# A change to a kernel

A Trainium2 kernel in raw Bass. Each change is traced through the code before it is run; then its result is given, and at the end why.

## The inputs

The reference program's inputs, by name, type and shape:

~~~text
x: float32 [128, 32, 128]
ctx_1024: float32 [128, 257, 128]
mask_BxSxS2_ik1: int32 [128, 32, 257]
L0_xattn_Wq: float32 [128, 128]
L0_xattn_bq: float32 [128]
L0_xattn_Wk: float32 [128, 128]
L0_xattn_bk: float32 [128]
L0_xattn_Wv: float32 [128, 128]
L0_xattn_bv: float32 [128]
L0_xattn_Wo: float32 [128, 128]
L0_xattn_bo: float32 [128]
L0_attn_w_q: float32 [128, 128]
L0_attn_w_k: float32 [128, 32]
L0_attn_w_v: float32 [128, 32]
L0_attn_w_o: float32 [128, 128]
L0_ffn_Wg: float32 [128, 8]
L0_ffn_W1: float32 [8, 128, 256]
L0_ffn_W2: float32 [8, 256, 128]
~~~

## The kernel

This version passes the check below. Parts that the changes do not touch are left out, as marked.

~~~python
from contextlib import ExitStack
import itertools
import numpy as np
import concourse.bass as bass
from concourse import mybir
F32 = mybir.dt.float32
I32 = mybir.dt.int32
F32R = mybir.dt.float32r
BF16 = mybir.dt.bfloat16
ALU = mybir.AluOpType
ACT = mybir.ActivationFunctionType
AX_X = mybir.AxisListType.X
P = 128
HD = 8
NG = 4
SQ = 32
# ... lines 17 to 54 left out
def perceiver_block(nc, x, ctx_in, mask, Wq, bq, Wk, bk, Wv, bv, Wo, bo,
# ... lines 56 to 60 left out
    NT = T // P
# ... lines 62 to 72 left out
    with ExitStack() as ctx:
        def sb(name, shape, dt=F32):
            return ctx.enter_context(nc.sbuf_tensor(name, shape, dt))
        def sem(name):
            return ctx.enter_context(nc.semaphore(name))
        banks01 = [ctx.enter_context(nc.psum_tensor(f"bank{i}", [P, 512], F32)) for i in range(2)]
        EB = ctx.enter_context(nc.psum_tensor("energy", [P, NG, 512], F32))
        banks67 = [ctx.enter_context(nc.psum_tensor(f"bank{i}", [P, 512], F32)) for i in (6, 7)]
        psum = [banks01[0][:, :], banks01[1][:, :]] + [EB[:, k, :] for k in range(NG)] \
# ... lines 82 to 101 left out
        sw_k = sb("sw_k", [P, NG * HD])
        sw_v = sb("sw_v", [P, NG * HD])
        sw_vg = sb("sw_vg", [P, NG, NG * HD])
# ... lines 105 to 107 left out
        X = sb("X", [P, NT, P])
# ... lines 109 to 115 left out
        STAT = sb("STAT", [P, NT, BT, 2, NG])
# ... lines 117 to 123 left out
        KB = sb("KB", [P, 4, BT, NG, SQ])
# ... lines 125 to 134 left out
        def sbc(name, shape, dt=F32):
            return cross.enter_context(nc.sbuf_tensor(name, shape, dt))
        KLT = sbc("KLT", [P, NB])
        KLB = sbc("KLB", [P, NB, 16])
        DIFF = sbc("DIFF", [P, 2, 4, NT, NG])
        MIN = sbc("MIN", [P, 4, NT, NG])
        TOTAL = sbc("TOTAL", [P, 4, NT, NG])
        COEF = sbc("COEF", [P, 2, NT, 4 * NG])
# ... lines 143 to 151 left out
        PR = sbc("PR", [P, BT, NG, KEYS])
        PT = sbc("PT", [P, 2, 2, NG, KEYS])
# ... lines 154 to 163 left out
        SX = sb("SX", [P, 4, 16, SQ])
        smx = sb("smx", [P, 4, 16])
# ... lines 166 to 178 left out
        def kilobyte(k):
            return QT[:, k * F:(k + 1) * F] if k < 16 else OT[:, (k - 16) * F:(k - 15) * F] if k < 32 else \
                (KB, QD, SX, SP)[(k - 32) // 8][:, (k % 8) // 2][
# ... lines 182 to 203 left out
        OTP = SX
# ... lines 205 to 230 left out
        KEPT = [[OT[:, e * 512:(e + 1) * 512] for e in range(E)],
                [(KB if e < 4 else QD)[:, e % 4, :, :, :].rearrange("p b h q -> p (b h q)") for e in range(E)],
                [(SX if e < 4 else SP)[:, e % 4, :, :].rearrange("p b k -> p (b k)") for e in range(E)]]
# ... lines 234 to 316 left out
        a_s = sem("a_s")
        a_mx = sem("a_mx")
# ... lines 319 to 388 left out
        def pipeline(eng, stages, n, width, lags):
            def step(t, j):
                for lag, body in stages:
                    if not isinstance(t, int) or 0 <= t - lag < n:
                        body(t - lag, (j - lag) % width)
            fill = width * ((lags + width - 1) // width + 1)
            for t in range(fill):
                step(t, t % width)
            if n // width - 1 > fill // width:
                with eng.Fori(fill // width, n // width - 1) as i:
                    for j in range(width):
                        step(i * width + j, j)
            for t in range(max(fill, n - width), n + lags):
                step(t, t % width)
# ... lines 403 to 412 left out
        N_S = 16 * (len(small_s) + 1 + NG)
        @block.sync
        def _(sp):
# ... lines 416 to 439 left out
            for g in range(NG):
                sp.dma_start(sw_o[g * 32:(g + 1) * 32, :],
                             w_o.rearrange("(k g d) c -> g k d c", k=NG, g=4)[g]).then_inc(ld_s, 16)
# ... lines 443 to 485 left out
        def _(act):
# ... lines 487 to 530 left out
            def exponents(i, r, g):
                p, k, t = pair(i, r)
                act.wait_ge(dve_min, 4 * p + (g + 1))
                for e in range(2):
                    b = 2 * (k % 2) + e
                    nc.scalar.activation(PR[:, b, g, :], EB[:, g, e * KEYS:(e + 1) * KEYS], ACT.Exp,
                                         bias=STAT[:, bass.ds(t, 1), b, 1, g:g + 1].rearrange("p a g -> p (a g)"),
                                         scale=-1.0,
                                         accum_out=STAT[:, bass.ds(t, 1), b, 0, g:g + 1]
                                         .rearrange("p a g -> p (a g)")).then_inc(act_exp, 1)
            def step(i, r):
                p, k, t = pair(i, r)
                start = isinstance(p, int)
                if not (start and not 1 <= p < NP - 1):
                    evac_k(i, r + 1)
                if not (start and p < 1):
                    evac_values(i, r)
                for g in range(NG):
                    exponents(i, r, g)
            evac_x(NT // 4 - 1, 1)
            evac_q(NT // 4 - 2, 0)
            evac_k(0, 0)
            evac_q(NT // 4 - 1, 1)
            evac_values(0, 0)
            evac_k(0, 1)
            act.wait_ge(vl_ok, 1)
            act.dma_start(v_last, VL[:, :]).then_inc(st_vl, 16)
            step_range(act, step)
            act.wait_ge(m_diff, 4)
            nc.scalar.activation(DIFF[:, :, :, :, :], DIFF[:, :, :, :, :], ACT.Exp).then_inc(m_exp, 1)
            def spread(u, j):
                if u % 2 == 0:
                    act.wait_ge(m_coef, u + 1)
                wait_reuse(act, pe_ra, u - 1)
                nc.scalar.activation(SPREAD[:, j, :, :].rearrange("p i (h d) -> p (i h) d", d=HD),
                                     COEF[:, 0, 4 * u:4 * u + 4, :].rearrange("p i (h a) -> p (i h) a", a=1)
                                     .broadcast_to([P, 64, HD]), ACT.Copy).then_inc(act_spread, 1)
            def evac_inverse(u, j):
                act.wait_ge(pe_ra, u + 1)
                wait_reuse(act, pool_t1, u - 1)
                nc.scalar.activation(RTO[:, j, :], psum[6 + j][:, :], ACT.Copy).then_inc(act_r, 1)
            for u in range(NT // 4 + 1):
                if u < NT // 4:
                    spread(u, u % 2)
                if u:
                    evac_inverse(u - 1, (u - 1) % 2)
            act.wait_ge(ld_ffn, 32)
            nc.scalar.activation(W1H[:, :, :], w1_s[:, :, :], ACT.Copy).then_inc(w1_h, 1)
            act.wait_ge(n1_std, 1)
            nc.scalar.activation(std[:, :], std[:, :], ACT.Sqrt).then_inc(n1_rstd, 1)
            nc.scalar.activation(warm[:, :], warm[:, :], ACT.Exp)
            def centre(t, j):
                wait_reuse(act, a_tr, t - 3)
                nc.scalar.activation(xn[:, 0, j, :], X[:, bass.ds(t, 1), :].rearrange("p a c -> p (a c)"), ACT.Identity,
                                     bias=shift[:, bass.ds(t, 1)], scale=rstd[:, bass.ds(t, 1)]).then_inc(a_xn, 1)
            def evac_xv(t, j):
                if static(t) and t == 0:
                    act.wait_ge(a_tr, 1)
                else:
                    act.wait_ge(a_v, t)
                wait_reuse(act, a_o, t - 4)
                parts = slice(0, 1) if static(t) and t == 0 else slice(0, 2)
                nc.scalar.activation(XV[:, j, parts, :],
                                     psum[0][:, 0:2 * P].rearrange("p (a c) -> p a c", a=2)[:, parts, :], ACT.Copy)\
                    .then_inc(a_xt, 1)
            def evac_last_values(t, j):
                if static(t) and t == NT - 1:
                    act.wait_ge(a_v, NT)
                    act.wait_ge(a_o, NT - 4)
                    nc.scalar.activation(XV[:, NT % 4, 1, :], psum[0][:, P:2 * P], ACT.Copy).then_inc(a_xt, 1)
            def exp_scores(t, j):
                act.wait_ge(a_sx, t + 1)
                nc.scalar.activation(SX[:, j, :, :], SX[:, j, :, :], ACT.Exp, scale=SCALE).then_inc(a_ex, 1)
            def evac_probs(t, j):
                act.wait_ge(a_pt, t + 1)
                wait_reuse(act, a_o, t - 3)
                nc.scalar.activation(SP[:, j, :, :].rearrange("p b k -> p (b k)"), psum[6][:, :],
                                     ACT.Copy).then_inc(a_sp, 1)
            def evac_o(t, j):
                act.wait_ge(a_o, t + 1)
                wait_reuse(act, a_wo, t - 3)
# ... lines 612 to 619 stand in the diff
                act.wait_ge(r_tr, u + 1)
                wait_reuse(act, r_lg, u - 1)
                wait_reuse(act, r_xl, min(u - 1, LATE))
                nc.scalar.activation(xg[:, h, :], psum[h][:, :], ACT.Copy).then_inc(r_xt, 1)
                if u < LATE:
                    nc.scalar.activation(XH[:, u * 512:(u + 1) * 512], psum[h][:, :], ACT.Copy).then_inc(r_xh, 1)
            for u in range(NT // 4):
                evac_router(u, u % 2)
            act.wait_ge(t_act, 1)
            nc.scalar.activation(PRB[:, :, :], PRB[:, :, :], ACT.Exp).then_inc(t_exp, 1)
            nc.scalar.activation(warm[:, :], warm[:, :], ACT.Gelu)
            def gelu(i, e):
                u = i * E + e
                for j in range(FC):
                    act.wait_ge(f_h, u * FC + (j + 1))
                    if j == 0 and not (isinstance(u, int) and u < 2):
                        act.wait_ge(f_y, u - 1)
                    nc.scalar.activation(HT[e % 2][j], psum[2 * (e % 2) + j][:, :], ACT.Gelu)\
                        .then_inc(f_g, 1)
            def keep(i, e):
                act.wait_ge(f_y, i * E + e + 1)
                nc.scalar.activation(KEPT[i][e], psum[4 + e % 2][:, :], ACT.Copy).then_inc(f_keep, 1)
            for u in range(LATE * E):
                gelu(u // E, u % E)
                if u:
                    keep((u - 1) // E, (u - 1) % E)
            keep(LATE - 1, E - 1)
            def evac_rows(t):
                act.wait_ge(s_t, t + 1)
                wait_reuse(act, s_h, t - 2)
                nc.scalar.activation(XST[:, t % 3, :], psum[6 + t % 2][:, 0:P], ACT.Copy).then_inc(s_xt, 1)
            def gelu_rows(t):
                act.wait_ge(s_h, t + 1)
                wait_reuse(act, s_y, t - 2)
                nc.scalar.activation(HST[:, t % 3, :], psum[t % 4][:, 0:F], ACT.Gelu).then_inc(s_g, 1)
            for t in range(SLOTS + 1):
                if t < SLOTS:
                    evac_rows(t)
                if t:
                    gelu_rows(t - 1)
        @block.gpsimd
        def _(pool):
            nc.gpsimd.memset(warm[:, :], 0.0).then_inc(warm_ok, 1)
            nc.gpsimd.memset(ones1[:, :], 1.0).then_inc(ones_ok, 1)
            nc.gpsimd.memset(zero_row[:, :], 0.0)
            nc.gpsimd.memset(fill[:, 0:ROW - 1], 0.0).then_inc(fill_ok, 1)
            nc.gpsimd.memset(fill[:, ROW - 1:ROW].bitcast(I32), NOWHERE).then_inc(fill_ok, 1)
            nc.gpsimd.memset(sw_vg[:, :, :], 0.0).then_inc(zero_ok, 1)
            def norm_queries(u, h):
                if u % 2 == 0:
                    pool.wait_ge(n0_inv, u // 2 + 1)
                wait_reuse(pool, n0_tr, u - 1)
                for j in (2, 3):
                    t = u * 4 + j
                    nc.gpsimd.tensor_scalar(xn[:, h, j, :], X[:, t, :], mv[:, t:t + 1, 0], rstd[:, t:t + 1],
                                            ALU.subtract, ALU.mult).then_inc(n0_xp, 1)
            def queries_by_head(t, k, first):
                if not first:
                    pool.wait_ge(pe_s, 2 * t - 2)
                nc.gpsimd.tensor_tensor(
                    QB[:, k, :, :, :],
                    QT[:, bass.ds(t * P, P)].rearrange("p (b a q) -> p b a q", b=BT, a=1).broadcast_to([P, BT, 4, SQ]),
                    headmask[:, :].rearrange("p (a h c) -> p a h c", a=1, c=1).broadcast_to([P, BT, 4, SQ]),
                    ALU.mult).then_inc(pool_q, 1)
            def masked_keys(k):
                nc.gpsimd.tensor_scalar(MZ[:, k, :, :], MK[:, k, :, :], 0.0, None, ALU.is_equal).then_inc(pool_m, 1)
            def keep_own(t, k):
                pool.wait_ge(ev_o, 2 * t + 2)
                own = OC[:, k, :].rearrange("p (b h q) -> p b h q", b=BT, h=4)
                nc.gpsimd.tensor_tensor(
                    own, own, headmask[:, :].rearrange("p (a h c) -> p a h c", a=1, c=1).broadcast_to([P, BT, 4, SQ]),
                    ALU.mult).then_inc(pool_c, 1)
                pool.wait_ge(pool_c, 2 * t + 1)
                nc.gpsimd.tensor_tensor(own[:, :, 0:2], own[:, :, 0:2], own[:, :, 2:4], ALU.add).then_inc(pool_c, 1)
                pool.wait_ge(pool_c, 2 * t + 2)
                nc.gpsimd.tensor_tensor(OT[:, bass.ds(t * P, P)].rearrange("p (b q) -> p b q", b=BT),
                                        own[:, :, 0], own[:, :, 1], ALU.add).then_inc(pool_o, 1)
            def tile(i, h, first):
                t = 2 * i + h
                for e in range(2):
# ... lines 700 to 729 left out
            qv = sw_q[:, :].rearrange("p (k g a f) -> p k g a f", k=NG, g=4, a=2)
            kv = sw_k[:, :].rearrange("p (k g a f) -> p k g a f", k=NG, g=1, a=2)
            for a in range(2):
                for w, s in ((0, a), (1, 1 - a)):
                    nc.gpsimd.tensor_copy(
                        wqk[:, w, :].rearrange("p (g k a f) -> p k g a f", k=NG, g=4, a=2)[:, :, :, a, :],
                        qv[:, :, :, s, :]).then_inc(wqk_ok, 1)
                    nc.gpsimd.tensor_copy(
                        wqk[:, 2 + w, :].rearrange("p (g k a f) -> p k g a f", k=NG, g=4, a=2)[:, :, :, a, :],
                        kv[:, :, :, s, :].broadcast_to([P, NG, 4, 4])).then_inc(wqk_ok, 1)
            for g in range(NG):
# ... lines 741 to 753 left out
            def coefficients(c):
                cs = slice(8 * c, 8 * c + 8)
                pool.wait_ge(m_inv, c + 1)
                for w in range(2):
                    nc.gpsimd.tensor_tensor(COEF[:, w, cs, :].rearrange("p i (g k) -> p k i g", g=NG),
# ... lines 759 to 783 left out
            def rotate(t, j):
                pool.wait_ge(a_tq, 2 * t + 2)
                wait_reuse(pool, a_s, t - 3)
                nc.gpsimd.tensor_tensor(QKR[:, j, :, :], TQ[:, j, 0::2, :], TQ[:, j, 1::2, :], ALU.add)\
                    .then_inc(a_qk, 1)
            def spread_keys(t, j):
                pool.wait_ge(a_qk, t + 1)
                nc.gpsimd.tensor_tensor(
                    KB[:, j, :, :, :],
                    QKR[:, j, 1, :].rearrange("p (b a q) -> p b a q", b=BT, a=1).broadcast_to([P, BT, NG, SQ]),
                    headmask[:, :].rearrange("p (a h c) -> p a h c", a=1, c=1).broadcast_to([P, BT, NG, SQ]),
                    ALU.mult).then_inc(a_kb, 1)
            def normalise_probs(t, j):
                pool.wait_ge(a_inv, t + 1)
                nc.gpsimd.tensor_tensor(
                    SX[:, j, :, :], SX[:, j, :, :],
                    sinv[:, j, :].rearrange("p (n a) -> p n a", a=1).broadcast_to([P, 16, SQ]),
                    ALU.mult).then_inc(a_pn, 1)
            pipeline(pool, [(2, rotate), (4, normalise_probs), (2, spread_keys)], NT, 4, 6)
# ... lines 803 to 828 left out
        def _(pe):
# ... lines 830 to 860 left out
            def energies(i, r):
# ... lines 862 to 864 left out
                for g in range(NG):
                    rows = slice(32 * g, 32 * g + 32)
                    mm(EB[:, g, :], SEL_Q[rows, :], MZ[rows, k, :, :].rearrange("p e k -> p (e k)"), stop=False)
# ... lines 868 to 870 left out
                for e in range(2):
                    for g in range(NG):
                        rows = slice(32 * g, 32 * g + 32)
                        cols = slice(e * KEYS, (e + 1) * KEYS)
                        last = mm(EB[:, g, cols],
# ... lines 876 to 889 left out
            def attend(i, r):
# ... lines 891 to 894 left out
                for e in range(2):
                    b = 2 * (k % 2) + e
                    for j in range(KC):
                        for g in range(NG):
# ... lines 899 to 951 left out
            for k in range(4):
                for b in range(BT):
                    last = mm(psum[2 + k][32 * b:32 * b + 32, 0:NT * 2 * NG],
# ... lines 955 to 987 left out
            pe.wait_ge(wqk_ok, 9 + NG)
# ... lines 989 to 1000 left out
            def self_values(t, j):
                wait_reuse(pe, a_xt, t + 1)
                for b in range(BT):
                    for g in range(NG):
# ... lines 1005 to 1011 left out
            def scores(t, j):
                for b in range(BT):
                    for h in range(4):
                        rows = slice(32 * h, 32 * h + 32)
                        last = mm(EB[32 * b:32 * b + 32, h, 0:P],
                                  QKR[rows, j, 0, b * SQ:(b + 1) * SQ],
                                  KB[rows, j, b, :, :].rearrange("p g k -> p (g k)"))
                last.then_inc(a_s, 1)
            def turn_probs(t, j):
                pe.wait_ge(a_pn, t + 1)
                wait_reuse(pe, a_sp, t)
                for b in range(BT):
                    last = tr(psum[6][:, b * P:(b + 1) * P],
                              SX[:, j, 4 * b:4 * b + 4, :].rearrange("p n k -> p (n k)"))
# ... lines 1026 to 1039 left out
            pipeline(pe, [(3, await_scores), (6, project_out), (3, scores), (1, project), (0, turn_x), (5, weigh_values),
# ... lines 1041 to 1161 left out
        def _(dve):
# ... lines 1163 to 1234 left out
            def key_minimum(i, r, g):
# ... lines 1236 to 1239 left out
                V.tensor_reduce(STAT[:, bass.ds(t, 1), b:b + 2, 1, g:g + 1].rearrange("p a b g -> p (a b g)"),
                                EB[:, g, :].rearrange("p (e k) -> p e k", e=2), AX_X, ALU.min).then_inc(dve_min, 1)
# ... lines 1242 to 1268 left out
                    key_minimum(i, r, 3)
                if later:
                    evac_turned(i, r - 1, 1)
                    evac_turned(i, r - 1, 3)
                if not (start and p + 3 >= NP):
                    turn_context(i, r + 3)
                if not last:
                    evac_turned(i, r, 0)
                    evac_turned(i, r, 2)
            dve.wait_ge(pe_vl, 1)
            V.tensor_copy(VL[:, :], psum[4][:, 0:P]).then_inc(vl_ok, 1)
            dve.wait_ge(pe_kl, 1)
            V.tensor_scalar(KLT[:, :], psum[5][:, 0:P], bias[:, 1:2], None, ALU.add).then_inc(klt_ok, 1)
            turn_context(0, 2)
            step_range(dve, step)
            step(NP // 4, 0)
            dve.wait_ge(pe_el, 1)
            dve.wait_ge(mlb_ok, 1)
            stat = EB[:, :, 0:NT * 2 * NG].rearrange("p k (i s g) -> p k i s g", i=NT, s=2)
            for k in range(4):
                V.tensor_tensor(ELAST[:, k, :, :],
                                psum[0].rearrange("p (i g k) -> p k i g", i=NT, g=NG)[:, k],
                                MLB[:, :].rearrange("p (i a) -> p i a", a=1).broadcast_to([P, NT, NG]),
                                ALU.add).then_inc(dve_c, 1)
            chain[0] += 4
            dve.wait_ge(dve_c, chain[0])
            dve.wait_ge(pe_stat, 1)
            for k in range(4):
                V.tensor_tensor(MIN[:, k, :, :], stat[:, k, :, 1, :], ELAST[:, k, :, :], ALU.min).then_inc(dve_c, 1)
            chain[0] += 4
            dve.wait_ge(dve_c, chain[0])
            V.tensor_tensor(ELAST, MIN[:, :, :, :], ELAST, ALU.subtract)
            for k in range(4):
                last = V.tensor_tensor(DIFF[:, 0, k, :, :], MIN[:, k, :, :], stat[:, k, :, 1, :], ALU.subtract)
                last.then_inc(m_diff, 1)
            evac_out(NP // 4, -1)
            dve.wait_ge(m_exp, 1)
            for k in range(4):
                V.tensor_tensor(TOTAL[:, k, :, :], DIFF[:, 0, k, :, :], stat[:, k, :, 0, :], ALU.mult)\
                    .then_inc(dve_c, 1)
            chain[0] += 4
            dve.wait_ge(dve_c, chain[0])
            link(V.tensor_tensor(TOTAL[:, :, :, :], TOTAL[:, :, :, :], DIFF[:, 1, :, :, :], ALU.add))
            def invert(c):
                part = TOTAL[:, :, 8 * c:8 * c + 8, :]
                V.reciprocal(part, part).then_inc(m_inv, 1)
            dve.wait_ge(x_biased, 1)
            def add_last(u, j):
                dve.wait_ge(pool_t1, u + 1)
                dve.wait_ge(pe_rb, u + 1)
                wait_reuse(dve, pe_x1, u - 1)
                V.tensor_tensor(OTP[:, 2 + j, :, :].rearrange("p n k -> p (n k)"),
                                OTP[:, j, :, :].rearrange("p n k -> p (n k)"), psum[j], ALU.add).then_inc(dve_otn, 1)
            def cross_residual(u, j):
                dve.wait_ge(pe_x1, u + 1)
                xi = X[:, 4 * u:4 * u + 4, :].rearrange("p i c -> p (i c)")
                V.tensor_tensor(xi, xi, psum[2 + j], ALU.add).then_inc(dve_x1, 1)
            def cross_statistics(u):
                dve.wait_ge(dve_x1, u + 1)
                for t in range(4 * u, 4 * u + 4):
                    V.bn_stats(stats[:, t, :], X[:, t, :]).then_inc(dve_st1, 1)
            invert(0)
            invert(1)
            for u in range(NT // 4 + 1):
                if u < NT // 4:
                    add_last(u, u % 2)
                if u in (0, 1):
                    invert(2 + u)
                if u:
                    cross_residual(u - 1, (u - 1) % 2)
                    cross_statistics(u - 1)
            dve.wait_ge(dve_st1, 2 * NT)
            moments(n1_std)
            inverse_root(n1_rstd, n1_shift)
            def rotary(t, j):
                dve.wait_ge(a_p, t + 1)
                wait_reuse(dve, a_qk, t - 3)
                for w in range(2):
                    V.tensor_tensor(
                        TQ[:, j, w::2, :].rearrange("p w (b s) -> p w b s", b=BT),
# ... lines 1349 to 1362 stand in the diff
                dve.wait_ge(a_ex, t + 1)
                V.tensor_reduce(ssum[:, j, :], SX[:, j, :, :], AX_X, ALU.add).then_inc(a_sum, 1)
            def invert_sums(t, j):
                dve.wait_ge(a_sum, t + 1)
                V.reciprocal(sinv[:, j, :], ssum[:, j, :]).then_inc(a_inv, 1)
            def residual(t, j):
                dve.wait_ge(a_wo, t + 1)
                xi = X[:, bass.ds(t, 1), :].rearrange("p a c -> p (a c)")
                V.tensor_tensor(xi, xi, psum[7][:, P:2 * P], ALU.add).then_inc(a_x2, 1)
            def statistics(t, j):
# ... lines 1373 to 1380 stand in the diff
            def norm_router(u, h):
                wait_reuse(dve, r_tr, u - 1)
                for j in range(4):
                    t = u * 4 + j
                    normalise(PAY[:, t - DENSE, 0:P] if t >= DENSE else xn[:, h, j, :], X[:, t, :], t).then_inc(r_xn, 1)
            def keep_logits(u, h):
                dve.wait_ge(r_lg, u + 1)
                V.tensor_copy(PRB[:, u * 4:(u + 1) * 4, :].rearrange("p i e -> p (i e)"),
                              psum[2 + h][:, 0:4 * E]).then_inc(r_cp, 1)
            for u in range(NT // 4 + 2):
                if u < NT // 4:
                    norm_router(u, u % 2)
                if u >= 2:
                    keep_logits(u - 2, u % 2)
            dve.wait_ge(r_cp, NT // 4)
            def over_experts(v):
                return v.rearrange("p (i a) -> p i a", a=1).broadcast_to([P, NT, E])
            link(V.tensor_reduce(rmx[:, :], PRB[:, :, :], AX_X, ALU.max))
            V.tensor_tensor(PRB[:, :, :], PRB[:, :, :], over_experts(rmx[:, :]), ALU.subtract).then_inc(t_act, 1)
            dve.wait_ge(t_exp, 1)
            link(V.tensor_reduce(rmx[:, :], PRB[:, :, :], AX_X, ALU.add))
            link(V.reciprocal(any_[:, :], rmx[:, :]))
            V.tensor_tensor(PRB[:, :, :], PRB[:, :, :], over_experts(any_[:, :]), ALU.mult).then_inc(t_dve, 1)
            dve.wait_ge(t_pe, 1)
            link(V.tensor_copy(PRT[:, :, :].rearrange("p a t -> p (a t)"), psum[6][:, 0:HALVES * P]))
            prt = PRT[:, :, :].rearrange("p a t -> p (a t)")
            cmpf = cmp_[:, :, :].rearrange("p a t -> p (a t)")
            nb = len(places)
            dve.wait_ge(wqk_ok, 9 + NG)
            for r, place in enumerate(places):
                now = digits[:, 0, :] if r == 0 else trial[:, :]
                for k in range(3):
                    last = V.tensor_scalar(QKR[:, k, :, :].rearrange("p a t -> p (a t)"), prt, now[:, k:k + 1].bitcast(F32), 0.0, ALU.is_ge, ALU.add,
                                           accum_out=cnt[:, k:k + 1])
                last.then_inc(t_dve, 1)
                if r + 1 < nb:
                    link(V.tensor_tensor(trial_next[:, :], thr[:, :].broadcast_to([P, 3]), digits[:, r + 1, :],
                                         ALU.bitwise_xor))
                dve.wait_ge(t_pe, 2 + r)
                link(V.tensor_scalar(above[:, :], psum[7][:, 0:3], CAP - 0.5, 0.0, ALU.is_ge, ALU.add,
                                     accum_out=digit[:, :]))
                link(V.tensor_scalar(digit_at[:, :], digit[:, :], float(1 << place), None, ALU.mult))
                if r + 1 < nb:
                    link(V.tensor_tensor(trial[:, :], trial_next[:, :], digit_at[:, :].broadcast_to([P, 3]),
                                         ALU.bitwise_xor))
                link(V.tensor_tensor(thr[:, :], thr[:, :], digit_at[:, :], ALU.bitwise_xor))
            thf = thr[:, :].bitcast(F32)
            for a in range(HALVES):
                V.tensor_scalar(EQ[:, a, :], PRT[:, a, :], thf, 0.0, ALU.is_equal, ALU.add, accum_out=tot[:, a:a + 1])\
                    .then_inc(dve_c, 1)
            chain[0] += HALVES
            V.tensor_scalar(GT[:, :, :].rearrange("p a t -> p (a t)"), prt, thf, 0.0, ALU.is_gt, ALU.add,
                            accum_out=cnt[:, 0:1]).then_inc(t_dve, 1)
            dve.wait_ge(dve_c, chain[0])
            dve.wait_ge(t_pe, 2 + nb)
            for a in range(HALVES):
                link(V.tensor_scalar(need[:, a:a + 1], psum[7][:, 0:1], -1.0, float(CAP), ALU.mult, ALU.add))
            link(V.tensor_tensor(need[:, :], need[:, :], psum[7][:, 1:1 + HALVES], ALU.subtract))
            for a in range(HALVES):
                link(V.tensor_tensor_scan(PFX[:, a, :], EQ[:, a, :], zero_row[:, :], 0.0, ALU.add, ALU.add))
                link(V.tensor_scalar(PFX[:, a, :], PFX[:, a, :], need[:, a:a + 1], None, ALU.is_le))
            link(V.tensor_tensor(PFX[:, :, :], PFX[:, :, :], EQ[:, :, :], ALU.mult))
            V.tensor_tensor(GT[:, :, :], GT[:, :, :], PFX[:, :, :], ALU.add).then_inc(t_dve, 1)
            dve.wait_ge(t_pe, 3 + nb)
            link(V.tensor_copy(SEL[:, :, :].rearrange("p i e -> p (i e)"), psum[6][:, 0:HALVES * P]))
            def choose(a, z):
                part = slice(a, z)
                n = z - a
                def over(v):
                    return v[:, part].rearrange("p (i a) -> p i a", a=1).broadcast_to([P, n, E])
                by_rank = rank[:, :].rearrange("p (a e) -> p a e", a=1).broadcast_to([P, n, E])
                key, sel, prb, rt = KEY[:, part, :], SEL[:, part, :], PRB[:, part, :], RT[:, part, :]
                link(V.tensor_tensor(rt, prb, sel, ALU.mult))
                link(V.scalar_tensor_tensor(key, sel, -1.0, rt, ALU.add, ALU.add))
                link(V.tensor_reduce(any_[:, part], key, AX_X, ALU.max))
                link(V.tensor_scalar(rmx[:, part], any_[:, part], 0.0, None, ALU.is_lt))
                link(V.copy_predicated(key, over(rmx).bitcast(I32), prb))
                link(V.tensor_reduce(any_[:, part], key, AX_X, ALU.max))
                link(V.tensor_tensor(key, key, over(any_), ALU.is_equal))
                link(V.tensor_tensor(key, key, by_rank, ALU.mult))
                link(V.tensor_reduce(rmx[:, part], key, AX_X, ALU.max))
# ... lines 1462 to 1473 left out
            V.tensor_reduce(PAY[:, :, 2 * P], GATE[:, DENSE:NT, :], AX_X, ALU.max).then_inc(s_gate, 1)
# ... lines 1475 to 1486 left out
            link(V.tensor_reduce(needed, FULL[:, :, :], AX_X, ALU.add))
# ... lines 1488 to 1493 left out
            link(V.tensor_reduce(SLOTF[:, :], CUM[:, :, :].rearrange("p e i -> p i e"), AX_X, ALU.add))
# ... lines 1495 to 1497 left out
            link(V.tensor_reduce(OWNF[:, :], PAST[:, :, :], AX_X, ALU.add))
# ... lines 1499 to 1538 left out
~~~

## The check

Each version is built for the chip and then run in the instruction-level simulator with its race detector on. The run must end, and the outputs must be finite and agree with the reference within bounds. A version can fail by a data race, a semaphore race, a deadlock, NaN or inf, wrong values, a read of memory that it has not written, or a refusal by the build. The simulator fills memory that was never written with NaN and refuses most reads of bytes that still belong to an earlier tile.

## Change 1, to the kernel above

~~~diff
--- before.py
+++ after.py
@@ -612,8 +612,8 @@
                 nc.scalar.activation(SO[:, j, :], psum[7][:, 0:P], ACT.Copy).then_inc(a_so, 1)
             act.wait_ge(n1_shift, 1)
             centre(0, 0)
-            pipeline(act, [(5, evac_probs), (0, evac_xv), (1, evac_last_values), (3, exp_scores), (5, evac_o),
-                           (-1, centre)], NT, 4, 6)
+            pipeline(act, [(1, evac_xv), (1, evac_last_values), (5, evac_probs), (-1, centre), (3, exp_scores),
+                           (5, evac_o)], NT, 4, 6)
             act.wait_ge(n2_std, 1)
             nc.scalar.activation(std[:, :], std[:, :], ACT.Sqrt).then_inc(n2_rstd, 1)
             def evac_router(u, h):
@@ -1349,14 +1349,15 @@
                         psum[1][:, :].rearrange("p (w b s) -> p w b s", w=4, b=BT)[:, w::2],
                         rope[:, w, :].rearrange("p (c d s) -> p c d s", c=1, d=1)
                         .broadcast_to([P, 2, BT, SQ]), ALU.mult).then_inc(a_tq, 1)
+            def energy():
+                return EB[:, :, 0:P].rearrange("p h (g k) -> p h g k", g=NG)
+            def maxima(t, j):
+                dve.wait_ge(a_s, t + 1)
+                V.tensor_reduce(smx[:, j, :].rearrange("p (h g) -> p h g", h=4), energy(), AX_X, ALU.max).then_inc(a_mx, 1)
             def shift_scores(t, j):
-                dve.wait_ge(a_s, t + 1)
-                energy = EB[:, :, 0:P].rearrange("p h (g k) -> p h g k", g=NG)
-                V.tensor_reduce(smx[:, j, :].rearrange("p (h g) -> p h g", h=4), energy, AX_X,
-                                ALU.max).then_inc(a_mx, 1)
                 wait_reuse(dve, a_pt, t - 3)
                 dve.wait_ge(a_mx, t + 1)
-                V.tensor_tensor(SX[:, j, :, :].rearrange("p (h g) k -> p h g k", h=4), energy,
+                V.tensor_tensor(SX[:, j, :, :].rearrange("p (h g) k -> p h g k", h=4), energy(),
                                 smx[:, j, :].rearrange("p (h g a) -> p h g a", h=4, a=1).broadcast_to([P, 4, NG, SQ]),
                                 ALU.subtract).then_inc(a_sx, 1)
             def sum_probs(t, j):
@@ -1373,8 +1374,8 @@
                 dve.wait_ge(a_x2, t + 1)
                 V.bn_stats(stats[:, bass.ds(t, 1), :].rearrange("p a s -> p (a s)"),
                            X[:, bass.ds(t, 1), :].rearrange("p a c -> p (a c)")).then_inc(a_st, 1)
-            pipeline(dve, [(4, sum_probs), (4, invert_sums), (6, residual), (3, shift_scores), (6, statistics),
-                           (1, rotary)], NT, 4, 6)
+            pipeline(dve, [(4, sum_probs), (6, residual), (4, invert_sums), (3, maxima), (6, statistics),
+                           (3, shift_scores), (1, rotary)], NT, 4, 6)
             dve.wait_ge(a_st, NT)
             moments(n2_std)
             inverse_root(n2_rstd)
~~~

### Trace

1. The diff, hunk by hunk.
- Hunk 1, ACT pipeline list: `evac_xv` goes from lag 0 to lag 1. `evac_xv` and `evac_last_values` now stand ahead of `evac_probs`, and `centre` moves ahead of `exp_scores` and `evac_o`. It touches psum[0], psum[6], XV, SP, xn, and the semaphores a_v, a_tr, a_o, a_xt, a_pt, a_sp, a_xn.
- Hunk 2, DVE: `shift_scores` is split. `maxima` takes the a_s wait, the max reduce into smx and the a_mx increment. `energy` becomes a function returning the same view of EB.
- Hunk 3, DVE pipeline list: `residual` moves ahead of `invert_sums`, and `maxima` and `shift_scores` stand at lag 3 with `statistics` between them.

2. Split of `shift_scores` (hunk 2). `maxima(t)` waits `a_s >= t + 1`, reads EB and increments a_mx to t+1. `shift_scores(t)` then waits `a_mx >= t + 1` before it reads smx and EB. Does the moved a_s wait leave the second EB read unguarded? Both run on DVE in the same step, `maxima` first, and the a_mx value can only come from a `maxima` that already passed a_s. PE may rewrite EB only after a later a_sx count, and a_sx is still incremented by `shift_scores`. The energy view covers 4 groups of 128 columns, as before. Operands, dtypes and shapes are unchanged.

3. The smx slot. `maxima(t)` overwrites smx[t%4], last read by `shift_scores(t-4)`. At DVE step s, `sum_probs(s-4)` waits `a_ex >= s-3`. That needs `exp_scores(s-4)`, which needs a_sx = s-3, the completion of `shift_scores(s-4)`. The slot's previous reader is `shift_scores(s-7)` when `maxima(s-3)` runs, so it has completed.

4. DVE order in step s. `residual(s-6)` waits a_wo >= s-5, from `project_out(s-6)` in PE step s. Could it hold back something that PE needs first? PE begins step s with `await_scores(s-3)` (body left out) and then `project_out(s-6)`. The rotated inputs of scores(s-3) come from `rotary(s-3)` in DVE step s-2 and Pool work in step s-1. Pool's `normalise_probs(s-5)` in step s-1 needs `invert_sums(s-5)` in DVE step s-1. The output copy `evac_o(s-6)` is in ACT step s-1 and needs nothing of DVE step s. Placing `residual` ahead of `invert_sums(s-4)` forms no visible cycle. X is ordered by a_x2 for `statistics`.

5. ACT start with `evac_xv` at lag 1. Before the pipeline: `centre(0)`. Step 0: `centre(1)`. Step 1: `evac_xv(0)` waits `a_tr >= 1`, then `centre(2)`. PE step 0 does `turn_x(0)` and PE step 1 does `project(0)`, which needs evac_xv(0), the first item of ACT step 1. Nothing blocks. XV's slot comes from `(j - lag) % width`, so t=0 still gets j=0.

6. ACT middle, step 9: `evac_xv(8)` waits a_v >= 8, meaning self_values(7), and a_o >= 4, meaning weigh_values(3). weigh_values has lag 5, so weigh_values(3) is PE step 8. It needs SP of t=3, written by `evac_probs(3)` in ACT step 8, one step earlier. If self_values stands behind weigh_values in PE step 8, the same line covers it. So the middle trips advance, even with `evac_probs` behind `evac_xv`.

7. `centre` earlier: `centre(t)` waits a_tr >= t-3, met by turn_x(t-4), four steps back. It waits for nothing that `exp_scores` or `evac_o` of that step produces.

8. The last trip of `evac_last_values`. It acts only for static t == NT-1. At lag 1 that is pipeline step NT, which the tail `for t in range(max(fill, n - width), n + lags)` reaches. In the new ACT step NT the order is:
- `evac_xv(NT-1)`;
- `evac_last_values(NT-1)`, with `act.wait_ge(a_v, NT)` and `act.wait_ge(a_o, NT - 4)`;
- `evac_probs(NT-5)`, at lag 5;
- then the rest.

9. Who brings a_o to NT-4? `evac_o(t)` waits `a_o >= t + 1`, so a_o reaches t+1 with the attention output of tile t. `evac_probs(t)` guards its 4-slot SP with `wait_reuse(act, a_o, t - 3)`. That treats count t-3 as the reader of SP slot (t-4)%4 being finished. So a_o = NT-4 is the finish of weigh_values(NT-5), the reader of SP for tile NT-5. The body of `weigh_values` is left out, but these two printed waits fix its meaning.

10. What does weigh_values(NT-5) need? It needs the SP data of tile NT-5, written only by `evac_probs(NT-5)`, which raises a_sp to NT-4. That copy is the next stage after `evac_last_values(NT-1)` on ACT. ScalarE's queue is strict FIFO and a wait holds what follows it, so the copy cannot overtake the wait.

11. Can another trip supply the count? In ACT step NT-1, `evac_probs` handled NT-6, so a_sp stands at NT-5. PE can finish weigh_values(NT-6), giving a_o = NT-5. That is one short of NT-4. With NT=16, for example, ACT waits for a_o >= 12 while a_o stays at 11, and evac_probs(11) sits behind the wait.

12. Does the earlier item pass, so that ACT really gets there? `evac_xv(NT-1)` needs a_v >= NT-1 and a_o >= NT-5. Both are PE step NT-1 work fed by evac_probs(NT-6), so it completes. The a_v >= NT wait may hang first if self_values(NT-1) follows weigh_values(NT-5) on PE. The rest of that list is left out, and either way ACT stays blocked. In the old list `evac_probs(NT-5)` came first in step NT, so the count could arrive.

13. Weighing. The DVE split and reorderings hold by a_s, a_mx and a_ex. The lag change is sound through the middle trips. The cycle in the tail is certain: ACT waits for a_o >= NT-4, PE needs a_sp = NT-4, and that increment is behind ACT's wait. No schedule avoids it, and no earlier race was found in the printed lines. The forecast is a deadlock at pipeline step NT.

Verdict before the run: it deadlocks (chance of passing: 4 in 100).

### Result

The version deadlocked.

~~~text
DeadlockException: Deadlock detected!
simulate(): machine quiescent with 19 timeline(s) still parked — deadlock:
  core 0 I-1952: parked on SemWait { wait: SyncWait { sync_type: semaphore, id: 184, ant_name: Some("a_v"), wait_mode: sem_ge_imm, wait_value: Some(32), wait_reg: None }, receive_overhead_ns: 4 }
  core 0 I-2764: parked on SemWait { wait: SyncWait { sync_type: semaphore, id: 196, ant_name: Some("a_inv"), wait_mode: sem_ge_imm, wait_value: Some(30), wait_reg: None }, receive_overhead_ns: 35 }
  core 0 I-371: parked on SemWait { wait: SyncWait { sync_type: semaphore, id: 232, ant_name: Some("s_own"), wait_mode: sem_ge_imm, wait_value: Some(1), wait_reg: None }, receive_overhead_ns: 0 }
  core 0 I-5862: parked on SemWait { wait: SyncWait { sync_type: semaphore, id: 199, ant_name: Some("a_sp"), wait_mode: sem_ge_imm, wait_value: Some(28), wait_reg: None }, receive_overhead_ns: 12 }
[cut]
~~~

## Trying a fix

Steps 8 to 12 found it. With NT = 32, ACT is parked on a_v >= 32 in `evac_last_values`, and the a_sp >= 28 wait is likely `weigh_values(27)`'s. A repair must put `evac_probs(27)` before that wait; reordering suffices, keeping `evac_xv` at lag 1.

~~~diff
--- before.py
+++ after.py
@@ -613,5 +613,5 @@
             act.wait_ge(n1_shift, 1)
             centre(0, 0)
-            pipeline(act, [(1, evac_xv), (1, evac_last_values), (5, evac_probs), (-1, centre), (3, exp_scores),
+            pipeline(act, [(1, evac_xv), (5, evac_probs), (1, evac_last_values), (-1, centre), (3, exp_scores),
                            (5, evac_o)], NT, 4, 6)
             act.wait_ge(n2_std, 1)
~~~

In step 32 `evac_xv(31)` raises a_xt to 32 and `evac_probs(27)` raises a_sp to 28 before ACT waits, so PE can finish the weighing and `self_values(31)`. All counts and slots stay. Other steps only skip `evac_last_values`. The remaining risk is a cycle or race in left-out PE waits behind the lag 1 copy, but the run reached the tail without one. Chance of passing: 93 in 100.

The patched version passed the check.

The pass confirms that the order of the last-tile stage was the fault; the patched version was not run on a chip. The patch cures it and keeps the lag of `evac_xv` and the DVE changes, none of which a run tested alone. It gives up only that stage's place ahead of `evac_probs`. A lag of 2 for `evac_last_values` would likely serve too. The try took the `a_sp >= 28` wait for one in the left-out body of `weigh_values`, and marked that likely. The printed line `wait_reuse(pe, a_sp, t)` of `turn_probs` would ask for the same count at tile 28, and the message does not tell the two apart; either wait needs `evac_probs(27)`.

## Why change 1 failed

The deciding rule, from the code and the message: on one in-order engine, a wait must not precede an instruction that the wait's own producer needs. The original list was protected because `(5, evac_probs)` stood first in it, ahead of `evac_last_values`. The Trainium skill's page "Debugging Trainium Hangs" lists unsatisfiable semaphore waits as a hang cause, so a chip would hang too; not run.

The trace in hindsight. The forecast of the trace was right, and steps 8 to 12 decided it.

Step 13, "ACT waits for a_o >= NT-4", names the second wait of the pair; the reported wait is the first, on a_v. Step 12 had allowed for that. Step 7, "four steps back", is false: `centre(t)` runs in step t-1 and `turn_x(t-4)` in step t-4, three steps back.

Step 11's NT=16 was only an example. Step 9 inferred the meaning of a_o from printed waits, and steps 6 and 12 rested on the left-out place of `self_values`; the parked a_v wait supports the order that step 12 allowed for. The patched version keeps the DVE split and the lag of `evac_xv`, and its pass agrees with steps 2 to 5, though no run tested those parts alone.

To carry over. When stages of a software pipeline are reordered on an in-order engine, trace the drain trips too: a stage that acts only on the last tile can wait for a count whose producer needs a stage now placed behind it.
